# A change to a kernel

A Trainium2 kernel in Tile for eight cores. Each change is traced through the code before it is run; then its result is given, and at the end why.

## The inputs

From the reference program:

~~~python
kernel_name = 'mk_flamingo_gated_d1_seqx_r8_8a0301'
~~~

The reference program's inputs, by name, type and shape, before any split over the cores:

~~~text
x: bfloat16 [128, 64, 128]
ctx_1024: bfloat16 [128, 64, 128]
g_xattn: bfloat16 [1]
g_ffn: bfloat16 [1]
L0_xattn_W_q: bfloat16 [128, 128]
L0_xattn_b_q: bfloat16 [128]
L0_xattn_W_k: bfloat16 [128, 128]
L0_xattn_b_k: bfloat16 [128]
L0_xattn_W_v: bfloat16 [128, 128]
L0_xattn_b_v: bfloat16 [128]
L0_xattn_W_o: bfloat16 [128, 128]
L0_xattn_b_o: bfloat16 [128]
L0_ffn_w_red: bfloat16 [128, 16]
L0_ffn_wg: bfloat16 [8, 16]
L0_ffn_W1: bfloat16 [8, 128, 256]
L0_ffn_b1: bfloat16 [8, 256]
L0_ffn_W2: bfloat16 [8, 256, 128]
L0_ffn_b2: bfloat16 [8, 128]
~~~

## The kernel

This version passes the check below. Parts that the changes do not touch are left out, as marked.

~~~python
from concourse import mybir, masks
from concourse.libnrt import PhysicalAddress, get_dma_mask_from_physical, logical_to_physical_core_id
AF = mybir.ActivationFunctionType
OP = mybir.AluOpType
AX = mybir.AxisListType
BF = mybir.dt.bfloat16
FH = mybir.dt.float16
F32 = mybir.dt.float32
I32 = mybir.dt.int32
ET = mybir.EngineType
def input_shard_spec():
    s = (("core_a", "core_b", "hbm"), None, None)
    return {"x": s, "ctx_1024": s}
BIAS = {'S01': -4.73, 'F1': 11.75, 'R1': -8.61, 'S10': 3.02, 'S00': 13.11, 'F0': 23.99, 'S11': -4.24, 'M1': -9.13, 'W0': 1.6, 'M0': -2.74, 'R0': 0.29}
LAT = {"T": 0.21, "D": 0.14, "A": 0.17, "P": 0.13, "Y": 0.1}
OWN = {"T": 0.06, "D": 0.06, "A": 0.14, "P": 0.1, "Y": 0.0}
def list_schedule(ops, arrive, bias, free, buf):
    n = len(ops)
    preds = [dict() for _ in range(n)]
    succ = [[] for _ in range(n)]
    lastw, rd, users = {}, {}, {}
    for o in ops:
# ... lines 23 to 47 left out
    todo = set(range(n))
# ... lines 49 to 89 left out
    order = sorted(range(n), key=lambda i: (start[i], i))
    return order, eng_of, start, fin
def kernel(tc, ins, outs):
    nc = tc.nc
    V, S, P, T, SY = nc.vector, nc.scalar, nc.gpsimd, nc.tensor, nc.sync
    out = outs[0]
    A = lambda n: ins["L0_xattn_" + n]
    F = lambda n: ins["L0_ffn_" + n]
    rows = lambda h: h[:, :, :].rearrange("b s d -> (b s) d")
    of = rows(out)
    G8 = [list(range(8))]
    with tc.sbuf_pool(name="sb", bufs=1) as pool, tc.psum_pool(name="ps", bufs=1) as pp:
        n_t = [0]
        def sb(shape, dt, name=None):
            n_t[0] += 1
            return pool.tile(shape, dt, name=name or f"t{n_t[0]}")
        def psS():
            n_t[0] += 1
            return pp.tile([128, 2, 512], F32, name=f"s{n_t[0]}", tag="S", bufs=2)
        def psw(dt=F32):
            n_t[0] += 1
            return pp.tile([128, 512 if dt == F32 else 1024], dt, name=f"w{n_t[0]}", tag="w", bufs=3)
# ... lines 112 to 117 left out
        W1 = sb([128, 8, 256], FH, "W1")
        W1a = sb([128, 8, 256], BF, "W1a")
        W1r = sb([128, 8, 256], BF, "W1r")
        W2 = sb([128, 8, 2, 128], BF, "W2")
        b2 = sb([8, 128], BF, "b2")
# ... lines 123 to 128 left out
        SY.dma_start(out=x_sb[:, 0], in_=tok(ins["x"], 0))
        S.dma_start(out=c_sb[:, 0], in_=tok(ins["ctx_1024"], 0))
        SY.dma_start(out=Wq[:], in_=A("W_q")[:, :])
        S.dma_start(out=Wk[:], in_=A("W_k")[:, :])
        SY.dma_start(out=cols[:, 0:1], in_=cv(A("b_q")))
        S.dma_start(out=Wv[:], in_=A("W_v")[:, :])
        S.preload_act_table_set("natural_log_exp_and_others")
        SY.dma_start(out=x_sb[:, 1], in_=tok(ins["x"], 1))
        SY.dma_start(out=c_sb[:, 1], in_=tok(ins["ctx_1024"], 1))
        SY.dma_start(out=Wo[:], in_=A("W_o")[:, :])
        SY.dma_start(out=gg[:, 0:1], in_=bc1(ins["g_xattn"]))
        SY.dma_start(out=wg[:], in_=F("wg")[:, :])
        SY.dma_start(out=wred[:], in_=F("w_red")[:, :])
        SY.dma_start(out=cols[:, 1:2], in_=cv(A("b_v")))
        SY.dma_start(out=cols[:, 2:3], in_=cv(A("b_o")))
        SY.dma_start(out=gg[:, 1:2], in_=bc1(ins["g_ffn"]))
        P.memset(W1r[96:128].rearrange("p e h -> p (e h)").bitcast(F32), 0.0)
        SY.dma_start(out=W1a[0:127], in_=F("W1")[:, 0:127, :].rearrange("e c h -> c e h"))
        SY.dma_start(out=W1a[127:128], in_=F("b1")[:, :].unsqueeze(0))
        SY.dma_start(out=W1r[0:127], in_=F("W1")[:, 127:128, :].rearrange("e c h -> c e h").to_broadcast([127, 8, 256]))
        SY.dma_start(out=W2[:], in_=F("W2")[:, :, :].rearrange("e (k h) c -> h e k c", k=2))
        SY.dma_start(out=b2[:], in_=F("b2")[:, :])
        R128 = 128 ** 0.5
        E128 = 128e-5
        r8 = 8 ** -0.5
        idb = sb([128, 128], BF, "idb")
        idh = sb([128, 128], FH, "idh")
        idf = sb([128, 128], F32, "idf")
        cenb = sb([128, 128], BF, "cenb")
        RB = sb([128, 264], F32, "RB")
        pi = sb([128, 1], I32, "pi")
        mi = sb([128, 1], I32, "mi")
        WkM = sb([128, 2, 128], BF, "WkM")
        WqM = sb([128, 2, 128], FH, "WqM")
        qm = sb([128, 2], F32, "qm")
        qb = sb([128, 2], F32, "qb")
        V2 = sb([128, 16, 8, 18], FH, "V2")
        ones = sb([1, 512], FH, "ones")
        onec = sb([128, 1], BF, "onec")
        epsc = sb([128, 1], F32, "epsc")
        mhalf = sb([128, 4], F32, "mhalf")
        mone = sb([128, 2], F32, "mone")
        tg = sb([128, 2], F32, "tg")
        x2T = sb([128, 2, 512], FH, "x2T")
        xT = sb([128, 2, 512], BF, "xT")
        cT = sb([128, 2, 512], BF, "cT")
        xnT = sb([128, 2, 512], FH, "xnT")
        qe = sb([128, 2, 2, 512], FH, "qe")
        ke = sb([128, 2, 8, 2, 64], FH, "ke")
        rec = sb([128, 4, 32], F32, "rec")
        ctx = sb([128, 4, 2, 128], FH, "ctx")
        aT = sb([128, 2, 4, 8, 16], FH, "aT")
        Pt = [[sb([128, 2, 4, 2, 64], BF, f"P{q}_{r}") for r in range(2)] for q in range(4)]
        x1 = sb([128, 2, 4, 128], F32, "x1")
        xcT = sb([128, 2, 512], FH, "xcT")
        sqT = sb([128, 2, 512], BF, "sqT")
        sc = sb([128, 2, 4], F32, "sc")
        cat = sb([128, 2, 4, 8], FH, "cat")
        catT = sb([8, 2, 512], FH, "catT")
        mb = sb([128, 2, 8, 512], FH, "mb")
        xm = sb([128, 2, 8, 512], FH, "xm")
        gt = sb([128, 2, 8, 2, 512], FH, "gt")
        Gh = sb([128, 8], BF, "Gh")
        Gl = sb([128, 8], BF, "Gl")
        WoG = sb([128, 136], FH, "WoG")
        rw = sb([1, 264], FH, "rw")
        qev = qe[:].rearrange("c f h (t b q) -> c f h t b q", t=4, q=16)
        Wvv = Wv[:].rearrange("c (j e d) -> c e j d", e=2, d=8)
        ops = []
        PS = {}
        half = [0]
        stage = ["W"]
        def op(eng, fn, r=(), w=(), alloc=None):
            eng = eng if isinstance(eng, dict) else dict([eng])
            ops.append(dict(i=len(ops), eng=eng, fn=fn, r=tuple(r), w=tuple(w), alloc=alloc, half=half[0], stage=stage[0]))
        def dv(n, rate=1.0, sc=0):
            return ("D", (64 + n / rate + 58 * sc) / 960)
        def ac(n, sc=0):
            return ("A", 0.055 + n / 1200 + 0.093 * sc)
        def po(c):
            return ("P", c)
        pc = [0.00083]
        def pe(n, k=1):
            return ("T", k * max(n * pc[0], 0.034))
        def E(k):
            return {"D": V, "A": S, "P": P}[k]
        def cp(k, o, i):
            if k == "A":
                S.copy(out=o, in_=i)
            else:
                E(k).tensor_copy(out=o, in_=i)
        def ps(key, dt=F32):
            PS[key] = psw(dt)
            return PS[key]
        arrive = dict(x0=2.35, c0=2.7, Wq=2.9, Wk=3.0, bq=3.3, Wv=3.6, x1=3.9, c1=4.3, Wo=4.7, g0=5.0, wg=5.3, wred=5.7, bv=6.1, bo=6.4, g1=6.8, W1a=8.8, W1r=10.2, W2=12.5, b2=12.9)
        zt = sb([128, 256], BF, "zt")
        dump = pp.tile([64, 256], F32, name="dump", tag="dump", bufs=1)
        op(dv(128), lambda k: V.memset(zt[:].bitcast(F32), 0.0), w=["zt"])
        op(dv(32), lambda k: V.memset(idb[:], 0.0), w=["idb"])
        op(po(0.07), lambda k: P.iota(pi[:], pattern=[[0, 1]], base=0, channel_multiplier=1), w=["pi"])
        op(po(0.24), lambda k: masks.make_identity(nc, idb[:], nomemset=True), r=["idb"], w=["idb"])
        op(po(0.23), lambda k: P.tensor_copy(out=idh[:], in_=idb[:]), r=["idb"], w=["idh"])
        op(po(0.23), lambda k: P.tensor_copy(out=RB[:, 136:264], in_=idb[:]), r=["idb"], w=["idf"])
        op(po(0.3), lambda k: P.tensor_scalar(out=RB[:, 8:136], in0=idb[:], scalar1=1.0, scalar2=-1.0 / 128, op0=OP.mult, op1=OP.add), r=["idb"], w=["cenf"])
        op(po(1.2), lambda k: P.memset(V2[:].rearrange("p a b c -> p (a b c)").bitcast(F32), 0.0), w=["V2z"])
        op(po(0.45), lambda k: P.memset(V2[0:64, :, :, 8:9], 1.0), r=["V2z"], w=["V2o0"])
        op(po(0.45), lambda k: P.memset(V2[64:128, :, :, 17:18], 1.0), r=["V2z"], w=["V2o1"])
        op(po(0.9), lambda k: P.memset(x2T[96:128], 1.0), w=["x2T"])
        op(dv(512), lambda k: V.memset(ones[:], 1.0), w=["ones"])
        op(dv(1), lambda k: V.memset(onec[:], 1.0), w=["onec"])
        op(dv(1), lambda k: V.memset(epsc[:], E128), w=["epsc"])
        op(dv(1), lambda k: V.memset(mhalf[:], -0.5), w=["mhalf"])
        op(dv(1), lambda k: V.memset(mone[:], -1.0), w=["mone"])
        op(dv(1), lambda k: V.tensor_scalar(out=mi[:], in0=pi[:], scalar1=4, scalar2=1, op0=OP.logical_shift_right, op1=OP.bitwise_and), r=["pi"], w=["mi"])
        op(dv(1), lambda k: V.tensor_scalar(out=qm[:, 1:2], in0=mi[:], scalar1=r8, scalar2=None, op0=OP.mult), r=["mi"], w=["qm1"])
        op(dv(1), lambda k: V.tensor_scalar(out=qm[:, 0:1], in0=qm[:, 1:2], scalar1=-1.0, scalar2=r8, op0=OP.mult, op1=OP.add), r=["qm1"], w=["qm0"])
        op(po(0.35), lambda k: P.memset(WkM[:].rearrange("p e n -> p (e n)").bitcast(F32), 0.0), w=["WkMz"])
        op(po(0.35), lambda k: P.memset(WqM[:].rearrange("p e n -> p (e n)").bitcast(F32), 0.0), w=["WqMz"])
        for e in range(2):
            op({**dict([po(0.25)]), **dict([dv(64)])}, lambda k, e=e: E(k).tensor_copy(out=WkM[:, e].rearrange("p (g f d) -> p g f d", f=2, d=8)[:, :, e], in_=Wk[:].rearrange("p (g f d) -> p g f d", f=2, d=8)[:, :, e]), r=["Wk", "WkMz"], w=[f"Wk{e}"])
        op(dv(128, 4), lambda k: V.tensor_scalar(out=cenb[:], in0=idb[:], scalar1=-1.0 / 128, scalar2=None, op0=OP.add), r=["idb"], w=["cenb"])
        op(dv(2, 1, 1), lambda k: V.tensor_scalar(out=qb[:], in0=qm[:], scalar1=cols[:, 0:1], scalar2=None, op0=OP.mult), r=["qm0", "qm1", "bq"], w=["qb"])
        def fwqc(k):
            w = ps("wqc")
            T.matmul(w[:, 0:128], lhsT=cenb[:], rhs=Wq[:], start=True, stop=True)
        op(pe(128), fwqc, r=["cenb", "Wq"], w=["wqc"], alloc=("w", "wqc"))
        for e in range(2):
            op(dv(64), lambda k, e=e: V.tensor_scalar(out=WqM[:, e].rearrange("p (g f d) -> p g f d", f=2, d=16)[:, :, e], in0=PS["wqc"][:, 0:128].rearrange("p (g f d) -> p g f d", f=2, d=16)[:, :, e], scalar1=R128 * r8, scalar2=None, op0=OP.mult), r=["wqc", "WqMz"], w=[f"Wqc{e}"])
        ge = sb([128, 2], F32)
        op(po(0.2), lambda k: P.tensor_scalar(out=ge[:], in0=gg[:], scalar1=40.0, scalar2=None, op0=OP.min), r=["g0", "g1"], w=["ge"])
        op(ac(2), lambda k: S.activation(out=ge[:], in_=ge[:], func=AF.Exp, scale=2.0), r=["ge"], w=["ge"])
        op(po(0.2), lambda k: P.tensor_scalar(out=ge[:], in0=ge[:], scalar1=1.0, scalar2=None, op0=OP.add), r=["ge"], w=["ge"])
        op(po(0.7), lambda k: P.tensor_tensor(out=ge[:], in0=ge[:], in1=mone[:], op=OP.pow), r=["ge", "mone"], w=["ge"])
        op(po(0.2), lambda k: P.tensor_scalar(out=tg[:], in0=ge[:], scalar1=-2.0, scalar2=1.0, op0=OP.mult, op1=OP.add), r=["ge"], w=["tg"])
        sq8 = sb([8, 16], F32)
        ss8 = sb([8, 1], F32)
# ... lines 265 to 275 left out
        def f1(k):
            w = ps("pr1")
            T.matmul(w[0:16, 0:8], lhsT=wgn[:], rhs=RB[0:8, 136:144], start=True, stop=True)
        op(pe(32), f1, r=["wgn", "idf"], w=["pr1"], alloc=("w", "pr1"))
        op({**dict([ac(8)]), **dict([dv(8)])}, lambda k: cp(k, wgT[:], PS["pr1"][0:16, 0:8]), r=["pr1"], w=["wgT"])
        def f2(k):
            w = ps("pr2")
            T.matmul(w[0:16, 0:128], lhsT=wred[:], rhs=cenb[:], start=True, stop=True)
        op(pe(128), f2, r=["wred", "cenb"], w=["pr2"], alloc=("w", "pr2"))
        op({**dict([ac(128)]), **dict([dv(128)])}, lambda k: cp(k, wrT[:], PS["pr2"][0:16, 0:128]), r=["pr2"], w=["wrT"])
        def f3(k):
            w = ps("pr3", BF)
            T.transpose(out=w[:, 0:128], in_=Wo[:], identity=idb[:])
        op(pe(128), f3, r=["Wo", "idb"], w=["pr3"], alloc=("w", "pr3"))
        op({**dict([ac(128)]), **dict([dv(128, 2)])}, lambda k: cp(k, WoT[:], PS["pr3"][:, 0:128]), r=["pr3"], w=["WoT"])
        def f4(k):
            w = ps("pr4")
            T.matmul(w[:, 0:8], lhsT=wrT[:], rhs=wgT[:], start=True, stop=True, skip_group_check=True)
            T.matmul(w[:, 8:9], lhsT=Wo[:], rhs=cols[:, 1:2], start=False, stop=True, skip_group_check=True)
# ... lines 295 to 300 left out
        def f5(k):
            w = ps("pr5")
            T.matmul(w[:, 0:8], lhsT=WoT[:], rhs=Gh[:], start=True, stop=False, skip_group_check=True)
            T.matmul(w[:, 0:8], lhsT=WoT[:], rhs=Gl[:], start=False, stop=True, skip_group_check=True)
            T.matmul(w[:, 8:136], lhsT=WoT[:], rhs=cenb[:], start=False, stop=True, skip_group_check=True)
        op(pe(70, 3), f5, r=["WoT", "Gh", "Gl", "cenb"], w=["pr5"], alloc=("w", "pr5"))
        op({**dict([ac(136)]), **dict([dv(136)])}, lambda k: cp(k, WoG[:], PS["pr5"][:, 0:136]), r=["pr5"], w=["WoG"])
        def f6(k):
            w = ps("pr6")
            T.matmul(w[0:1, 0:264], lhsT=bc[:], rhs=RB[:], start=True, stop=True)
# ... lines 311 to 314 left out
        stage[0] = "F"
        def tr4(key, src, ident, dt):
            def f(k):
                w = ps(key, dt)
                for t in range(4):
                    T.transpose(out=w[:, t * 128:(t + 1) * 128], in_=src(t), identity=ident[:])
            return f
        perm = lambda a: a.rearrange("c (t b q) -> c b t q", t=4, q=16)
        for hf in range(2):
            H = str(hf)
# ... lines 325 to 339 left out
            def fb(k, r=r, H=H):
                w = ps("rB" + H)
                for t in range(4):
                    T.matmul(w[:, t * 128:(t + 1) * 128], lhsT=r[:, t:t + 1].to_broadcast([128, 128]), rhs=idh[:], start=(t == 0), stop=True, skip_group_check=True)
# ... lines 344 to 350 left out
                def fk(k, hf=hf, H=H, e=e):
                    w = ps(f"wk{H}{e}")
                    T.matmul(w[:], lhsT=WkM[:, e], rhs=cT[:, hf], start=True, stop=True)
# ... lines 354 to 356 left out
                def fq(k, hf=hf, H=H, e=e):
                    w = ps(f"wq{H}{e}")
                    T.matmul(w[:], lhsT=WqM[:, e], rhs=xnT[:, hf], start=True, stop=True)
                op(pe(512), fq, r=["xnT" + H, f"Wqc{e}"], w=[f"wq{H}{e}"], alloc=("w", f"wq{H}{e}"))
                def fqe(k, hf=hf, H=H, e=e):
                    i_ = PS[f"wq{H}{e}"][:]
                    if k == "A":
                        S.activation(out=qe[:, hf, e], in_=i_, func=AF.Identity, bias=qb[:, e:e + 1])
                    else:
                        V.tensor_scalar(out=qe[:, hf, e], in0=i_, scalar1=qb[:, e:e + 1], scalar2=None, op0=OP.add)
                op({**dict([ac(512, 1)]), **dict([dv(512, 1, 1)])}, fqe, r=[f"wq{H}{e}", "qb"], w=[f"qe{H}{e}"])
            for e in range(2):
                def fv(k, hf=hf, H=H, e=e):
                    w = ps(f"wv{H}{e}")
                    for b in range(8):
                        T.matmul(w[64 * e:64 * e + 64, b * 64:(b + 1) * 64], lhsT=cT[:, hf, b * 64:(b + 1) * 64], rhs=Wvv[:, e], start=(b == 0), stop=True, skip_group_check=True, tile_position=(0, 64 * e))
                op(pe(64, 8), fv, r=["cT" + H, "Wv"], w=[f"wv{H}{e}"], alloc=("w", f"wv{H}{e}"))
                def fve(k, hf=hf, H=H, e=e):
                    wv = PS[f"wv{H}{e}"][:].rearrange("p (b j d) -> p b j d", b=8, d=8)
                    cp(k, V2[64 * e:64 * e + 64, hf * 8:hf * 8 + 8, :, 9 * e:9 * e + 8], wv[64 * e:64 * e + 64])
                op({**dict([ac(512)]), **dict([dv(512)])}, fve, r=[f"wv{H}{e}", "V2z"], w=[f"V{H}{e}"])
            for qh in range(2):
                stage[0] = f"S{qh}"
                pc[0] = 0.00054
                qd = 2 * hf + qh
                Q = str(qd)
                for rp in range(2):
                    def fs(k, qd=qd, rp=rp, hf=hf, b0=qh * 4):
                        s = PS[f"s{qd}{rp}"] = psS()
                        for i in range(4):
                            for kk in range(2):
                                rg = rp * 2 + kk
                                sl = slice(32 * rg, 32 * rg + 32)
                                T.matmul(s[:, kk, i * 128:(i + 1) * 128], lhsT=ke[sl, hf, b0 + i].rearrange("c e n -> c (e n)"), rhs=qev[sl, hf, :, :, b0 + i], start=(i == 0), stop=True, skip_group_check=True, tile_position=(32 * rg, 0))
                    op(pe(128, 5), fs, r=[f"ke{H}0", f"ke{H}1", f"qe{H}0", f"qe{H}1"], w=[f"s{qd}{rp}"], alloc=("S", f"s{qd}{rp}"))
                    def fe(k, qd=qd, rp=rp):
                        S.activation(out=Pt[qd][rp][:].rearrange("p k b h q -> p (k b h q)"), in_=PS[f"s{qd}{rp}"][:].rearrange("p k n -> p (k n)"), func=AF.Exp)
                    op(ac(1024), fe, r=[f"s{qd}{rp}"], w=[f"P{qd}{rp}"])
                    def fp(k, qd=qd, rp=rp):
                        w = PS[f"wp{qd}"] if rp else ps(f"wp{qd}")
                        wv = w[:, 0:288].rearrange("p (a j n) -> p a j n", a=2, n=18)
                        for kk in range(2):
                            for hp in range(2):
                                j = (rp * 2 + kk) * 2 + hp
                                for i in range(4):
                                    po_ = 64 * (i % 2)
                                    T.matmul(wv[po_:po_ + 64, i // 2, j], lhsT=Pt[qd][rp][:, kk, i, hp], rhs=V2[:, qd * 4 + i, j], start=(rp + kk + hp == 0 and i < 2), stop=True, skip_group_check=True, tile_position=(0, po_))
                    op(pe(18, 16), fp, r=[f"P{qd}{rp}", f"V{H}0", f"V{H}1", "V2o0", "V2o1"] + ([f"wp{qd}"] if rp else []), w=[f"wp{qd}"], alloc=None if rp else ("w", f"wp{qd}"))
                op(("D", 0.27), lambda k, qd=qd: V.reciprocal(out=rec[:, qd], in_=PS[f"wp{qd}"][:, 0:288].rearrange("p (n d) -> p n d", d=9)[:, :, 8]), r=["wp" + Q], w=["rec" + Q])
                op(dv(256, 1, 1), lambda k, qd=qd: V.scalar_tensor_tensor(out=ctx[:, qd].rearrange("p a (n d) -> p (a n) d", d=8), in0=PS[f"wp{qd}"][:, 0:288].rearrange("p (n d) -> p n d", d=9)[:, :, 0:8], scalar=tg[:, 0:1], in1=rec[:, qd].unsqueeze(2).to_broadcast([128, 32, 8]), op0=OP.mult, op1=OP.mult), r=["wp" + Q, "rec" + Q, "tg"], w=["ctx" + Q])
                def ft(k, qd=qd):
                    w = ps(f"wt{qd}", FH)
                    for a in range(2):
                        T.transpose(out=w[:, a * 128:(a + 1) * 128], in_=ctx[:, qd, a], identity=idh[:])
                op(pe(128, 2), ft, r=["ctx" + Q, "idh"], w=["wt" + Q], alloc=("w", "wt" + Q))
                op({**dict([ac(256)]), **dict([dv(256, 2)])}, lambda k, qd=qd, hf=hf, b0=qh * 4: cp(k, aT[:, hf, :, b0:b0 + 4], PS[f"wt{qd}"][:, 0:256].rearrange("c (b t q) -> c t b q", t=4, q=16)), r=["wt" + Q], w=["aT" + Q])
        for hf in range(2):
            H = str(hf)
            half[0] = hf
            stage[0] = "R"
            aq = [f"aT{2 * hf}", f"aT{2 * hf + 1}"]
            aF = aT[:, hf].rearrange("c t b q -> c (t b q)")
            def fxc(k, hf=hf, H=H, aF=aF):
                w = ps("xc" + H)
                T.matmul(w[:], lhsT=cenb[:], rhs=xT[:, hf], start=True, stop=False)
                T.matmul(w[:], lhsT=rw[:, 8:136], rhs=ones[:], start=False, stop=False)
                T.matmul(w[:], lhsT=WoG[:, 8:136], rhs=aF, start=False, stop=True)
            op(pe(512, 3), fxc, r=["cenb", "xT" + H, "rw", "ones", "WoG"] + aq, w=["xc" + H], alloc=("w", "xc" + H))
            def fxe(k, hf=hf, H=H):
                if k == "A":
                    S.activation(out=xcT[:, hf], in_=PS["xc" + H][:], func=AF.Copy, scale=R128)
                else:
                    V.tensor_scalar(out=xcT[:, hf], in0=PS["xc" + H][:], scalar1=R128, scalar2=None, op0=OP.mult)
            op({**dict([ac(512)]), **dict([dv(512)])}, fxe, r=["xc" + H], w=["xcT" + H])
            op(dv(512, 2), lambda k, hf=hf: V.tensor_tensor(out=sqT[:, hf], in0=xcT[:, hf], in1=xcT[:, hf], op=OP.mult), r=["xcT" + H], w=["sqT" + H])
            def fl(k, hf=hf, H=H, aF=aF):
                l = ps("l" + H)
                for t in range(4):
                    T.matmul(l[:, t * 8:t * 8 + 8], lhsT=ones[:, 0:128], rhs=rw[:, 0:8], start=(t == 0), stop=False, skip_group_check=True)
                for t in range(4):
                    lx = xT[:, hf, t * 128:(t + 1) * 128]
                    T.matmul(l[:, t * 8:t * 8 + 8], lhsT=lx, rhs=Gh[:], start=False, stop=False, skip_group_check=True)
                    T.matmul(l[:, t * 8:t * 8 + 8], lhsT=lx, rhs=Gl[:], start=False, stop=False, skip_group_check=True)
                for t in range(4):
                    T.matmul(l[:, t * 8:t * 8 + 8], lhsT=aF[:, t * 128:(t + 1) * 128], rhs=WoG[:, 0:8], start=False, stop=True, skip_group_check=True)
            op(pe(8, 16), fl, r=["xT" + H, "rw", "ones", "Gh", "Gl", "WoG"] + aq, w=["l" + H], alloc=("w", "l" + H))
            def fvm(k, hf=hf, H=H):
                w = ps("vm" + H)
                for t in range(4):
                    T.matmul(w[:, t:t + 1], lhsT=sqT[:, hf, t * 128:(t + 1) * 128], rhs=onec[:], start=(t == 0), stop=True, skip_group_check=True)
            op(pe(8, 4), fvm, r=["sqT" + H, "onec"], w=["vm" + H], alloc=("w", "vm" + H))
            mx = sb([128, 4], F32)
            dl = sb([128, 4, 8], F32)
            r2 = sb([128, 4], F32)
            rh = sb([128, 4], FH)
            z = sb([128, 4], F32)
            mxb = mx[:].unsqueeze(2).to_broadcast([128, 4, 8])
            rb = r2[:].unsqueeze(2).to_broadcast([128, 4, 8])
            LL = lambda H=H: PS["l" + H][:, 0:32].rearrange("p (t e) -> p t e", e=8)
            op(dv(32), lambda k, mx=mx, LL=LL: V.tensor_reduce(out=mx[:], in_=LL(), axis=AX.X, op=OP.max), r=["l" + H], w=["mx" + H])
            op(dv(32), lambda k, mxb=mxb, LL=LL, hf=hf: V.tensor_tensor(out=cat[:, hf], in0=LL(), in1=mxb, op=OP.is_ge), r=["l" + H, "mx" + H], w=["cat" + H])
            def fwo(k, hf=hf, H=H):
                w = ps("wo" + H, FH)
                for t in range(4):
                    T.transpose(out=w[0:8, t * 128:(t + 1) * 128], in_=cat[:, hf, t], identity=idh[:])
            op(pe(128, 4), fwo, r=["cat" + H, "idh"], w=["wo" + H], alloc=("w", "wo" + H))
            op({**dict([ac(512)]), **dict([dv(512, 2)])}, lambda k, hf=hf, H=H: cp(k, catT[:, hf], PS["wo" + H][0:8, 0:512]), r=["wo" + H], w=["catT" + H])
            for e in range(8):
                op(("Y", 0.4) if e % 2 == 0 else po(0.55), lambda k, hf=hf, e=e: (SY if k == "Y" else P).dma_start(out=mb[:, hf, e], in_=catT[e:e + 1, hf].unsqueeze(1).to_broadcast([1, 128, 512])), r=["catT" + H], w=[f"mb{H}{e}"])
            op(dv(32), lambda k, dl=dl, mxb=mxb, LL=LL: V.tensor_tensor(out=dl[:], in0=LL(), in1=mxb, op=OP.subtract), r=["l" + H, "mx" + H], w=["dl" + H])
            if hf == 0:
                op(ac(4, 1), lambda k, r2=r2, H=H: S.activation(out=r2[:], in_=PS["vm" + H][:, 0:4], func=AF.Ln, scale=1.0 / 128, bias=epsc[:]), r=["vm" + H, "epsc"], w=["lr" + H])
                op(ac(4), lambda k, r2=r2, rh=rh: S.activation(out=rh[:], in_=r2[:], func=AF.Exp, scale=-0.5), r=["lr" + H], w=["rh" + H])
                op(ac(4), lambda k, r2=r2, rh=rh: S.activation(out=r2[:], in_=r2[:], func=AF.Exp, scale=-0.5), r=["lr" + H, "rh" + H], w=["r2" + H])
            else:
                op(dv(4), lambda k, r2=r2, H=H: V.tensor_scalar(out=r2[:], in0=PS["vm" + H][:, 0:4], scalar1=1.0 / 128, scalar2=E128, op0=OP.mult, op1=OP.add), r=["vm" + H], w=["lr" + H])
                op(po(1.1), lambda k, r2=r2: P.tensor_tensor(out=r2[:], in0=r2[:], in1=mhalf[:], op=OP.pow), r=["lr" + H, "mhalf"], w=["r2" + H])
                op(dv(4), lambda k, r2=r2, rh=rh: V.tensor_copy(out=rh[:], in_=r2[:]), r=["r2" + H], w=["rh" + H])
            def fb2(k, rh=rh, H=H):
                w = ps("rC" + H)
                for t in range(4):
                    T.matmul(w[:, t * 128:(t + 1) * 128], lhsT=rh[:, t:t + 1].to_broadcast([128, 128]), rhs=idh[:], start=(t == 0), stop=True, skip_group_check=True)
            op(pe(128, 4), fb2, r=["rh" + H, "idh"], w=["rC" + H], alloc=("w", "rC" + H))
            op(dv(512), lambda k, hf=hf, H=H: V.tensor_tensor(out=x2T[0:127, hf], in0=xcT[0:127, hf], in1=PS["rC" + H][0:127], op=OP.mult), r=["xcT" + H, "rC" + H, "x2T"], w=["x2T" + H])
            def fx1(k, hf=hf, H=H, aF=aF):
                w = ps("x1_" + H)
                T.matmul(w[:], lhsT=idb[:], rhs=x_sb[:, hf].rearrange("p t d -> p (t d)"), start=True, stop=False, skip_group_check=True)
                T.matmul(w[:], lhsT=ones[:, 0:128], rhs=rw[:, 136:264].unsqueeze(1).to_broadcast([1, 4, 128]), start=False, stop=False, skip_group_check=True)
                for t in range(4):
                    T.matmul(w[:, t * 128:(t + 1) * 128], lhsT=aF[:, t * 128:(t + 1) * 128], rhs=Wo[:], start=False, stop=True, skip_group_check=True)
            op(pe(512, 3), fx1, r=["x" + H, "idb", "rw", "ones", "Wo"] + aq, w=["x1_" + H], alloc=("w", "x1_" + H))
            op({**dict([ac(512)]), **dict([dv(512)])}, lambda k, hf=hf, H=H: cp(k, x1[:, hf].rearrange("p t d -> p (t d)"), PS["x1_" + H][:]), r=["x1_" + H], w=["x1" + H])
            op(dv(32), lambda k, dl=dl, rb=rb: V.tensor_tensor(out=dl[:], in0=dl[:], in1=rb, op=OP.mult), r=["dl" + H, "r2" + H], w=["dl" + H])
            if hf == 0:
                op(ac(32), lambda k, dl=dl: S.activation(out=dl[:], in_=dl[:], func=AF.Exp, scale=R128), r=["dl" + H], w=["dl" + H])
                op(("A", 1.3), lambda k: S.preload_act_table(AF.Gelu), r=[f"P{q}{p}" for q in range(4) for p in range(2)] + ["rh0", "r20", "dl0"], w=["gelu"])
            else:
                th = sb([128, 4, 8], F32)
                op(ac(32), lambda k, dl=dl, th=th: S.activation(out=th[:], in_=dl[:], func=AF.Tanh, scale=0.5 * R128), r=["dl" + H, "gelu"], w=["th" + H])
                op(dv(32), lambda k, dl=dl, th=th: V.tensor_scalar(out=dl[:], in0=th[:], scalar1=-1.0, scalar2=1.0, op0=OP.mult, op1=OP.add), r=["th" + H], w=["dl" + H])
                op(("D", 0.35), lambda k, dl=dl: V.reciprocal(out=dl[:], in_=dl[:]), r=["dl" + H], w=["dl" + H])
                op(dv(32), lambda k, dl=dl, th=th: V.scalar_tensor_tensor(out=dl[:], in0=th[:], scalar=1.0, in1=dl[:], op0=OP.add, op1=OP.mult), r=["dl" + H, "th" + H], w=["dl" + H])
            op(dv(32), lambda k, dl=dl, z=z: V.tensor_reduce(out=z[:], in_=dl[:], axis=AX.X, op=OP.add), r=["dl" + H], w=["z" + H])
            op(dv(32), lambda k, z=z: V.reciprocal(out=z[:], in_=z[:]), r=["z" + H], w=["z" + H])
            op(dv(4, 1, 1), lambda k, z=z, hf=hf: V.tensor_scalar(out=sc[:, hf], in0=z[:], scalar1=tg[:, 1:2], scalar2=None, op0=OP.mult), r=["z" + H, "tg"], w=["sc" + H])
        pc[0] = 0.00052
        for hf in range(2):
            H = str(hf)
            half[0] = hf
            stage[0] = "M"
            for e in range(8):
                op(dv(512, 2), lambda k, hf=hf, e=e: V.tensor_tensor(out=xm[:, hf, e], in0=x2T[:, hf], in1=mb[:, hf, e], op=OP.mult), r=["x2T" + H, "x2T", f"mb{H}{e}"], w=[f"xm{H}{e}"])
                def fu(k, hf=hf, e=e, H=H):
                    h = PS[f"h{H}{e}"] = psS()
                    for c in range(2):
                        T.matmul(h[:, c], lhsT=W1[:, e, c * 128:(c + 1) * 128], rhs=xm[:, hf, e], start=True, stop=True)
                op(pe(512, 2), fu, r=[f"xm{H}{e}", f"W1_{e}"], w=[f"h{H}{e}"], alloc=("S", f"h{H}{e}"))
                op(ac(1024), lambda k, hf=hf, e=e, H=H: S.activation(out=gt[:, hf, e], in_=PS[f"h{H}{e}"][:], func=AF.Gelu), r=[f"h{H}{e}", "gelu"], w=[f"g{H}{e}"])
                def fd(k, hf=hf, e=e, H=H):
                    o = ps("o" + H) if e == 0 else PS["o" + H]
                    for c in range(2):
                        for t in range(4):
                            T.matmul(o[:, t * 128:(t + 1) * 128], lhsT=gt[:, hf, e, c, t * 128:(t + 1) * 128], rhs=W2[:, e, c], start=(e + c + t == 0), stop=False, skip_group_check=True)
                op(pe(128, 8), fd, r=[f"g{H}{e}", "W2"] + (["o" + H] if e else []), w=["o" + H], alloc=("w", "o" + H) if e == 0 else None)
            def ff(k, hf=hf, H=H):
                for t in range(4):
                    T.matmul(PS["o" + H][:, t * 128:(t + 1) * 128], lhsT=catT[0:8, hf, t * 128:(t + 1) * 128], rhs=b2[:], start=False, stop=True, skip_group_check=True)
            op(pe(128, 4), ff, r=["catT" + H, "b2", "o" + H], w=["o" + H])
            for t in range(4):
                op(dv(128, 1, 1), lambda k, hf=hf, H=H, t=t: V.scalar_tensor_tensor(out=y[hf][:, t], in0=PS["o" + H][:, t * 128:(t + 1) * 128], scalar=sc[:, hf, t:t + 1], in1=x1[:, hf, t], op0=OP.mult, op1=OP.add), r=["o" + H, "sc" + H, "x1" + H], w=[f"y{H}{t}"])
        def bias(o):
            return BIAS.get(o["stage"] + str(o["half"]), 0.0)
        order, eng_of, start, fin = list_schedule(ops, arrive, bias, dict(T=0.0, D=0.0, A=1.4, P=1.0, Y=9.0), dict(w=3, S=2))
        users = {k: {o["i"] for o in ops if k in o["w"]} for k in ("y00", "y01", "y02", "y03")}
        cut = max(order.index(i) for i in users["y00"] | users["y01"] | users["y02"] | users["y03"]) + 1
        parts = [order[:cut], order[cut:]]
        fill, last = {}, 0.5
        for i in order:
            if eng_of[i] == "T":
                fill[i] = max(0, int((start[i] - last - 0.1) / (0.215 if start[i] < 5.0 else 0.135)))
                last = fin[i]
        def run(part):
            with tc.manual_schedule(engines={ET.PE, ET.DVE, ET.Activation, ET.Pool}):
                for i in part:
                    for _ in range(fill.get(i, 0)):
                        T.matmul(dump[:], lhsT=zt[:, 0:64], rhs=zt[:], start=True, stop=True, skip_group_check=True)
                    ops[i]["fn"](eng_of[i])
        with tc.collective(replica_groups=G8, shared_outs=[land[c][r][:] for c in range(2) for r in range(1, 8)], sems=14) as cc:
            for hf in range(2):
                run(parts[hf])
                for arm in tc.SwitchCoreId([ET.Pool, ET.SP]):
                    r = arm.logical % 8
                    if r:
                        dst = logical_to_physical_core_id(arm.logical - r)
                        pa = PhysicalAddress.from_phys(dst, node_id=arm.node_id_4)
                        mask = get_dma_mask_from_physical(arm.pa.phys, dst)
                        cc.remote_dma(land[hf][r][:], y[hf][:], remote_sem=cc.sems[hf * 7 + r - 1], pid=pa.pnc, routing_id=pa.rid, dma_engine_mask=mask)
                    else:
                        ot = lambda q: of[q * 1024 + hf * 512:q * 1024 + (hf + 1) * 512, :].rearrange("(p t) d -> p t d", t=4)
                        SY.dma_start(out=ot(0), in_=y[hf][:])
                        if hf == 0:
                            cc.wait_entry_barrier(synchronizes=[land[c][q][:] for c in range(2) for q in range(1, 8)])
                        for q in range(1, 8):
                            m = get_dma_mask_from_physical(logical_to_physical_core_id(arm.logical + q), arm.pa.phys)
                            cc.wait_inc(cc.sems[hf * 7 + q - 1], bin(m).count("1"), acquire=[land[hf][q][:]])
                            SY.dma_start(out=ot(q), in_=land[hf][q][:])
~~~

## The check

Each version is built for the chip and then run in the instruction-level simulator with its race detector on. The run must end, and the outputs must be finite and agree with the reference within bounds. A version can fail by a data race, a semaphore race, a deadlock, NaN or inf, wrong values, a read of memory that it has not written, or a refusal by the build. The simulator fills memory that was never written with NaN and refuses most reads of bytes that still belong to an earlier tile. Tile gives a tile its slot at its first write; tiles of one tag take their slots in the order in which the code first writes them, while other ready work may be reordered; a deadlock over slots is found when the kernel is built.

## Change 1, to the kernel above

~~~diff
--- before.py
+++ after.py
@@ -198,9 +198,9 @@
         PS = {}
         half = [0]
         stage = ["W"]
-        def op(eng, fn, r=(), w=(), alloc=None):
+        def op(eng, fn, r=(), w=(), alloc=None, redo=None, bank=False):
             eng = eng if isinstance(eng, dict) else dict([eng])
-            ops.append(dict(i=len(ops), eng=eng, fn=fn, r=tuple(r), w=tuple(w), alloc=alloc, half=half[0], stage=stage[0]))
+            ops.append(dict(i=len(ops), eng=eng, fn=fn, r=tuple(r), w=tuple(w), alloc=alloc, half=half[0], stage=stage[0], redo=redo or fn, bank=bank))
         def dv(n, rate=1.0, sc=0):
             return ("D", (64 + n / rate + 58 * sc) / 960)
         def ac(n, sc=0):
@@ -217,12 +217,16 @@
                 S.copy(out=o, in_=i)
             else:
                 E(k).tensor_copy(out=o, in_=i)
+        live = [None]
         def ps(key, dt=F32):
-            PS[key] = psw(dt)
+            if live[0] is None:
+                PS[key] = psw(dt)
+            elif key not in live[0]:
+                PS[key] = dump if dt == F32 else dump[:].bitcast(dt)
             return PS[key]
         arrive = dict(x0=2.35, c0=2.7, Wq=2.9, Wk=3.0, bq=3.3, Wv=3.6, x1=3.9, c1=4.3, Wo=4.7, g0=5.0, wg=5.3, wred=5.7, bv=6.1, bo=6.4, g1=6.8, W1a=8.8, W1r=10.2, W2=12.5, b2=12.9)
         zt = sb([128, 256], BF, "zt")
-        dump = pp.tile([64, 256], F32, name="dump", tag="dump", bufs=1)
+        dump = pp.tile([128, 512], F32, name="dump", tag="dump", bufs=1)
         op(dv(128), lambda k: V.memset(zt[:].bitcast(F32), 0.0), w=["zt"])
         op(dv(32), lambda k: V.memset(idb[:], 0.0), w=["idb"])
         op(po(0.07), lambda k: P.iota(pi[:], pattern=[[0, 1]], base=0, channel_multiplier=1), w=["pi"])
@@ -410,6 +414,25 @@
                         T.transpose(out=w[:, a * 128:(a + 1) * 128], in_=ctx[:, qd, a], identity=idh[:])
                 op(pe(128, 2), ft, r=["ctx" + Q, "idh"], w=["wt" + Q], alloc=("w", "wt" + Q))
                 op({**dict([ac(256)]), **dict([dv(256, 2)])}, lambda k, qd=qd, hf=hf, b0=qh * 4: cp(k, aT[:, hf, :, b0:b0 + 4], PS[f"wt{qd}"][:, 0:256].rearrange("c (b t q) -> c t b q", t=4, q=16)), r=["wt" + Q], w=["aT" + Q])
+        flag = sb([1, 1], I32, "flag")
+        g1 = sb([128, 128], BF)
+        g2 = sb([128, 128], BF)
+        stage[0] = "G"
+        recv = rec[:].rearrange("p a n -> p (a n)")
+        rk = [f"rec{q}" for q in range(4)]
+        op(po(0.25), lambda k: P.tensor_scalar(out=g1[:], in0=recv, scalar1=1e30, scalar2=None, op0=OP.is_le), r=rk, w=["g1"])
+        op(po(0.25), lambda k: P.tensor_scalar(out=g2[:], in0=recv, scalar1=1e-30, scalar2=None, op0=OP.is_ge), r=rk, w=["g2"])
+        op(po(0.25), lambda k: P.tensor_tensor(out=g1[:], in0=g1[:], in1=g2[:], op=OP.mult), r=["g1", "g2"], w=["gz"])
+        def fg(k):
+            w = ps("fl")
+            T.matmul(w[0:1, 0:128], lhsT=onec[:], rhs=g1[:], start=True, stop=True)
+        op(pe(128), fg, r=["gz", "onec"], w=["fl"], alloc=("w", "fl"))
+        op(dv(128), lambda k: V.tensor_reduce(out=flag[:], in_=PS["fl"][0:1, 0:128], axis=AX.X, op=OP.min), r=["fl"], w=["flag"])
+        def mbx(hf, e):
+            def f(k):
+                T.matmul(dump[:], lhsT=idh[0:8, e:e + 1].to_broadcast([8, 128]), rhs=catT[:, hf], start=True, stop=True)
+                V.tensor_copy(out=mb[:, hf, e], in_=dump[:])
+            return f
         for hf in range(2):
             H = str(hf)
             half[0] = hf
@@ -462,12 +485,17 @@
             op(pe(128, 4), fwo, r=["cat" + H, "idh"], w=["wo" + H], alloc=("w", "wo" + H))
             op({**dict([ac(512)]), **dict([dv(512, 2)])}, lambda k, hf=hf, H=H: cp(k, catT[:, hf], PS["wo" + H][0:8, 0:512]), r=["wo" + H], w=["catT" + H])
             for e in range(8):
-                op(("Y", 0.4) if e % 2 == 0 else po(0.55), lambda k, hf=hf, e=e: (SY if k == "Y" else P).dma_start(out=mb[:, hf, e], in_=catT[e:e + 1, hf].unsqueeze(1).to_broadcast([1, 128, 512])), r=["catT" + H], w=[f"mb{H}{e}"])
+                op(("Y", 0.4) if e % 2 == 0 else po(0.55), lambda k, hf=hf, e=e: (SY if k == "Y" else P).dma_start(out=mb[:, hf, e], in_=catT[e:e + 1, hf].unsqueeze(1).to_broadcast([1, 128, 512])), r=["catT" + H], w=[f"mb{H}{e}"], bank=True, redo=mbx(hf, e))
             op(dv(32), lambda k, dl=dl, mxb=mxb, LL=LL: V.tensor_tensor(out=dl[:], in0=LL(), in1=mxb, op=OP.subtract), r=["l" + H, "mx" + H], w=["dl" + H])
+            def fln(k, r2=r2, H=H):
+                V.tensor_scalar(out=r2[:], in0=PS["vm" + H][:, 0:4], scalar1=1.0 / 128, scalar2=E128, op0=OP.mult, op1=OP.add)
+            def frs(k, r2=r2, rh=rh):
+                P.tensor_tensor(out=r2[:], in0=r2[:], in1=mhalf[:], op=OP.pow)
+                V.tensor_copy(out=rh[:], in_=r2[:])
             if hf == 0:
-                op(ac(4, 1), lambda k, r2=r2, H=H: S.activation(out=r2[:], in_=PS["vm" + H][:, 0:4], func=AF.Ln, scale=1.0 / 128, bias=epsc[:]), r=["vm" + H, "epsc"], w=["lr" + H])
-                op(ac(4), lambda k, r2=r2, rh=rh: S.activation(out=rh[:], in_=r2[:], func=AF.Exp, scale=-0.5), r=["lr" + H], w=["rh" + H])
-                op(ac(4), lambda k, r2=r2, rh=rh: S.activation(out=r2[:], in_=r2[:], func=AF.Exp, scale=-0.5), r=["lr" + H, "rh" + H], w=["r2" + H])
+                op(ac(4, 1), lambda k, r2=r2, H=H: S.activation(out=r2[:], in_=PS["vm" + H][:, 0:4], func=AF.Ln, scale=1.0 / 128, bias=epsc[:]), r=["vm" + H, "epsc"], w=["lr" + H], redo=fln)
+                op(ac(4), lambda k, r2=r2, rh=rh: S.activation(out=rh[:], in_=r2[:], func=AF.Exp, scale=-0.5), r=["lr" + H], w=["rh" + H], redo=frs)
+                op(ac(4), lambda k, r2=r2, rh=rh: S.activation(out=r2[:], in_=r2[:], func=AF.Exp, scale=-0.5), r=["lr" + H, "rh" + H], w=["r2" + H], redo=lambda k: None)
             else:
                 op(dv(4), lambda k, r2=r2, H=H: V.tensor_scalar(out=r2[:], in0=PS["vm" + H][:, 0:4], scalar1=1.0 / 128, scalar2=E128, op0=OP.mult, op1=OP.add), r=["vm" + H], w=["lr" + H])
                 op(po(1.1), lambda k, r2=r2: P.tensor_tensor(out=r2[:], in0=r2[:], in1=mhalf[:], op=OP.pow), r=["lr" + H, "mhalf"], w=["r2" + H])
@@ -487,11 +515,16 @@
             op(pe(512, 3), fx1, r=["x" + H, "idb", "rw", "ones", "Wo"] + aq, w=["x1_" + H], alloc=("w", "x1_" + H))
             op({**dict([ac(512)]), **dict([dv(512)])}, lambda k, hf=hf, H=H: cp(k, x1[:, hf].rearrange("p t d -> p (t d)"), PS["x1_" + H][:]), r=["x1_" + H], w=["x1" + H])
             op(dv(32), lambda k, dl=dl, rb=rb: V.tensor_tensor(out=dl[:], in0=dl[:], in1=rb, op=OP.mult), r=["dl" + H, "r2" + H], w=["dl" + H])
+            th = sb([128, 4, 8], F32)
+            def fsg(k, dl=dl, th=th):
+                S.activation(out=th[:], in_=dl[:], func=AF.Tanh, scale=0.5 * R128)
+                V.tensor_scalar(out=dl[:], in0=th[:], scalar1=-1.0, scalar2=1.0, op0=OP.mult, op1=OP.add)
+                V.reciprocal(out=dl[:], in_=dl[:])
+                V.scalar_tensor_tensor(out=dl[:], in0=th[:], scalar=1.0, in1=dl[:], op0=OP.add, op1=OP.mult)
             if hf == 0:
-                op(ac(32), lambda k, dl=dl: S.activation(out=dl[:], in_=dl[:], func=AF.Exp, scale=R128), r=["dl" + H], w=["dl" + H])
-                op(("A", 1.3), lambda k: S.preload_act_table(AF.Gelu), r=[f"P{q}{p}" for q in range(4) for p in range(2)] + ["rh0", "r20", "dl0"], w=["gelu"])
+                op(ac(32), lambda k, dl=dl: S.activation(out=dl[:], in_=dl[:], func=AF.Exp, scale=R128), r=["dl" + H], w=["dl" + H], redo=fsg)
+                op(("A", 1.3), lambda k: S.preload_act_table(AF.Gelu), r=[f"P{q}{p}" for q in range(4) for p in range(2)] + ["rh0", "r20", "dl0"], w=["gelu"], redo=lambda k: None)
             else:
-                th = sb([128, 4, 8], F32)
                 op(ac(32), lambda k, dl=dl, th=th: S.activation(out=th[:], in_=dl[:], func=AF.Tanh, scale=0.5 * R128), r=["dl" + H, "gelu"], w=["th" + H])
                 op(dv(32), lambda k, dl=dl, th=th: V.tensor_scalar(out=dl[:], in0=th[:], scalar1=-1.0, scalar2=1.0, op0=OP.mult, op1=OP.add), r=["th" + H], w=["dl" + H])
                 op(("D", 0.35), lambda k, dl=dl: V.reciprocal(out=dl[:], in_=dl[:]), r=["dl" + H], w=["dl" + H])
@@ -510,25 +543,116 @@
                     h = PS[f"h{H}{e}"] = psS()
                     for c in range(2):
                         T.matmul(h[:, c], lhsT=W1[:, e, c * 128:(c + 1) * 128], rhs=xm[:, hf, e], start=True, stop=True)
-                op(pe(512, 2), fu, r=[f"xm{H}{e}", f"W1_{e}"], w=[f"h{H}{e}"], alloc=("S", f"h{H}{e}"))
-                op(ac(1024), lambda k, hf=hf, e=e, H=H: S.activation(out=gt[:, hf, e], in_=PS[f"h{H}{e}"][:], func=AF.Gelu), r=[f"h{H}{e}", "gelu"], w=[f"g{H}{e}"])
+                def fur(k, hf=hf, e=e, H=H):
+                    if f"h{H}{e}" in live[0]:
+                        h = PS[f"h{H}{e}"]
+                        for c in range(2):
+                            T.matmul(h[:, c], lhsT=W1[:, e, c * 128:(c + 1) * 128], rhs=xm[:, hf, e], start=True, stop=True)
+                        return
+                    for c in range(2):
+                        T.matmul(dump[:], lhsT=W1[:, e, c * 128:(c + 1) * 128], rhs=xm[:, hf, e], start=True, stop=True)
+                        S.activation(out=gt[:, hf, e, c], in_=dump[:], func=AF.Gelu)
+                op(pe(512, 2), fu, r=[f"xm{H}{e}", f"W1_{e}"], w=[f"h{H}{e}"], alloc=("S", f"h{H}{e}"), redo=fur, bank=True)
+                op(ac(1024), lambda k, hf=hf, e=e, H=H: S.activation(out=gt[:, hf, e], in_=PS[f"h{H}{e}"][:], func=AF.Gelu), r=[f"h{H}{e}", "gelu"], w=[f"g{H}{e}"], redo=lambda k: None)
                 def fd(k, hf=hf, e=e, H=H):
                     o = ps("o" + H) if e == 0 else PS["o" + H]
                     for c in range(2):
                         for t in range(4):
                             T.matmul(o[:, t * 128:(t + 1) * 128], lhsT=gt[:, hf, e, c, t * 128:(t + 1) * 128], rhs=W2[:, e, c], start=(e + c + t == 0), stop=False, skip_group_check=True)
-                op(pe(128, 8), fd, r=[f"g{H}{e}", "W2"] + (["o" + H] if e else []), w=["o" + H], alloc=("w", "o" + H) if e == 0 else None)
+                def fdr(k, fd=fd, hf=hf, e=e, H=H):
+                    if "o" + H in live[0]:
+                        fd(k)
+                        return
+                    PS["o" + H] = oacc
+                    for c in range(2):
+                        for t in range(4):
+                            T.matmul(dump[:, t * 128:(t + 1) * 128], lhsT=gt[:, hf, e, c, t * 128:(t + 1) * 128], rhs=W2[:, e, c], start=(c + t == 0), stop=True, skip_group_check=True)
+                    if e == 0:
+                        V.tensor_copy(out=oacc[:], in_=dump[:])
+                    else:
+                        V.tensor_tensor(out=oacc[:], in0=oacc[:], in1=dump[:], op=OP.add)
+                op(pe(128, 8), fd, r=[f"g{H}{e}", "W2"] + (["o" + H] if e else []), w=["o" + H], alloc=("w", "o" + H) if e == 0 else None, redo=fdr, bank=True)
             def ff(k, hf=hf, H=H):
                 for t in range(4):
                     T.matmul(PS["o" + H][:, t * 128:(t + 1) * 128], lhsT=catT[0:8, hf, t * 128:(t + 1) * 128], rhs=b2[:], start=False, stop=True, skip_group_check=True)
-            op(pe(128, 4), ff, r=["catT" + H, "b2", "o" + H], w=["o" + H])
+            def ffr(k, ff=ff, hf=hf, H=H):
+                if "o" + H in live[0]:
+                    ff(k)
+                    return
+                for t in range(4):
+                    T.matmul(dump[:, t * 128:(t + 1) * 128], lhsT=catT[0:8, hf, t * 128:(t + 1) * 128], rhs=b2[:], start=(t == 0), stop=True, skip_group_check=True)
+                V.tensor_tensor(out=oacc[:], in0=oacc[:], in1=dump[:], op=OP.add)
+            op(pe(128, 4), ff, r=["catT" + H, "b2", "o" + H], w=["o" + H], redo=ffr, bank=True)
             for t in range(4):
                 op(dv(128, 1, 1), lambda k, hf=hf, H=H, t=t: V.scalar_tensor_tensor(out=y[hf][:, t], in0=PS["o" + H][:, t * 128:(t + 1) * 128], scalar=sc[:, hf, t:t + 1], in1=x1[:, hf, t], op0=OP.mult, op1=OP.add), r=["o" + H, "sc" + H, "x1" + H], w=[f"y{H}{t}"])
+        oacc = sb([128, 512], F32, "oacc")
+        ebase = sb([128, 512], F32, "ebase")
+        qs = sb([128, 2, 64], FH, "qs")
+        sx = sb([128, 512], F32, "sx")
+        smax = sb([128, 8], F32, "smax")
+        sp = sb([128, 512], BF, "sp")
+        def redo(part, rest):
+            later = set()
+            for i in rest:
+                later |= set(ops[i]["r"]) | set(ops[i]["w"])
+            live[0] = {ops[i]["alloc"][1] for i in part if ops[i]["alloc"] and ops[i]["alloc"][1] in later}
+            V.memset(ebase[:], 2.718281828459045)
+            for qd in range(4):
+                hf, b0 = qd // 2, 4 * (qd % 2)
+                for i in range(4):
+                    V.tensor_copy(out=qs[:].rearrange("p h (t q) -> p h t q", t=4), in_=qev[:, hf, :, :, b0 + i])
+                    for rg in range(4):
+                        sl = slice(32 * rg, 32 * rg + 32)
+                        T.matmul(dump[:, rg * 128:(rg + 1) * 128], lhsT=qs[sl].rearrange("p h n -> p (h n)"), rhs=ke[sl, hf, b0 + i].rearrange("c e n -> c (e n)"), start=(rg == 0), stop=True, skip_group_check=True, tile_position=(32 * rg, 0))
+                    dv3 = dump[:].rearrange("p (a n) -> p a n", n=64)
+                    V.tensor_reduce(out=smax[:], in_=dv3, axis=AX.X, op=OP.max)
+                    V.tensor_tensor(out=sx[:].rearrange("p (a n) -> p a n", n=64), in0=dv3, in1=smax[:].unsqueeze(2).to_broadcast([128, 8, 64]), op=OP.subtract)
+                    P.tensor_tensor(out=sx[:], in0=ebase[:], in1=sx[:], op=OP.pow)
+                    V.tensor_copy(out=sp[:], in_=sx[:])
+                    db = dump[:].bitcast(BF)
+                    for rg in range(4):
+                        T.transpose(out=db[:, rg * 128:(rg + 1) * 128], in_=sp[:, rg * 128:(rg + 1) * 128], identity=idb[:])
+                    for rg in range(4):
+                        V.tensor_copy(out=Pt[qd][rg // 2][:, rg % 2, i].rearrange("p h q -> p (h q)"), in_=db[:, rg * 128:(rg + 1) * 128])
+                for o in ops:
+                    if o["stage"][0] == "S" and o["w"][0] in (f"wp{qd}", f"rec{qd}", f"ctx{qd}", f"wt{qd}", f"aT{qd}"):
+                        o["fn"]("D")
+            todo = [i for i in sorted(part) if ops[i]["stage"] in ("R", "M")]
+            wr, pred = {}, {}
+            rds = {}
+            for i in todo:
+                pred[i] = {wr[k] for k in ops[i]["r"] + ops[i]["w"] if k in wr} | {j for k in ops[i]["w"] for j in rds.get(k, ()) if j != i}
+                for k in ops[i]["r"]:
+                    rds.setdefault(k, set()).add(i)
+                for k in ops[i]["w"]:
+                    wr[k] = i
+                    rds[k] = set()
+            done, opened = set(), None
+            while len(done) < len(todo):
+                pick = None
+                for i in todo:
+                    if i in done or not pred[i] <= done:
+                        continue
+                    o = ops[i]
+                    own = o["alloc"] and not o["bank"] and o["alloc"][1] not in live[0]
+                    if not own and not o["bank"]:
+                        pick = i
+                        break
+                    if opened is None and pick is None:
+                        pick = i
+                o = ops[pick]
+                if o["alloc"] and not o["bank"] and o["alloc"][1] not in live[0]:
+                    opened = o["alloc"][1]
+                o["redo"]("D" if "D" in o["eng"] else "")
+                done.add(pick)
+                if opened and all(i in done for i in todo if opened in ops[i]["r"] + ops[i]["w"]):
+                    opened = None
+            live[0] = None
         def bias(o):
             return BIAS.get(o["stage"] + str(o["half"]), 0.0)
         order, eng_of, start, fin = list_schedule(ops, arrive, bias, dict(T=0.0, D=0.0, A=1.4, P=1.0, Y=9.0), dict(w=3, S=2))
-        users = {k: {o["i"] for o in ops if k in o["w"]} for k in ("y00", "y01", "y02", "y03")}
-        cut = max(order.index(i) for i in users["y00"] | users["y01"] | users["y02"] | users["y03"]) + 1
+        users = {k: {o["i"] for o in ops if k in o["w"]} for k in ("y00", "y01", "y02", "y03", "flag")}
+        cut = max(order.index(i) for i in users["y00"] | users["y01"] | users["y02"] | users["y03"] | users["flag"]) + 1
         parts = [order[:cut], order[cut:]]
         fill, last = {}, 0.5
         for i in order:
@@ -539,11 +663,15 @@
             with tc.manual_schedule(engines={ET.PE, ET.DVE, ET.Activation, ET.Pool}):
                 for i in part:
                     for _ in range(fill.get(i, 0)):
-                        T.matmul(dump[:], lhsT=zt[:, 0:64], rhs=zt[:], start=True, stop=True, skip_group_check=True)
+                        T.matmul(dump[0:64, 0:256], lhsT=zt[:, 0:64], rhs=zt[:], start=True, stop=True, skip_group_check=True)
                     ops[i]["fn"](eng_of[i])
         with tc.collective(replica_groups=G8, shared_outs=[land[c][r][:] for c in range(2) for r in range(1, 8)], sems=14) as cc:
             for hf in range(2):
                 run(parts[hf])
+                if hf == 0:
+                    fv = nc.values_load(flag[:], engines={ET.PE, ET.DVE, ET.Activation, ET.Pool}, skip_runtime_bounds_check_because="only compared")
+                    with tc.If(fv != 1, preferred_fallthrough_block=False):
+                        redo(*parts)
                 for arm in tc.SwitchCoreId([ET.Pool, ET.SP]):
                     r = arm.logical % 8
                     if r:
~~~

### Trace

1. The diff, in order.
- `op` gains `redo` and `bank`.
- `ps` returns `dump` (or a bitcast of it) for a key not in `live[0]`, once `live[0]` is set.
- `dump` grows from [64, 256] to [128, 512] F32.
- Stage "G" is new: `g1`, `g2`, PSUM key `fl` (tag w), and `flag`.
- `mbx` broadcasts `catT` rows by matmul through `dump`.
- `fln`, `frs` and `fsg` are replacements for the half-0 Ln/Exp steps. `th` moves above the branch.
- `fur`, `fdr` and `ffr` are MLP replacements through `dump` and `oacc`.
- `oacc`, `ebase`, `qs`, `sx`, `smax` and `sp` are new SBUF tiles. `redo(part, rest)` recomputes scores and then stages R and M.
- `cut` also covers `flag`. The fill matmuls are sliced to `dump[0:64, 0:256]`.
- After part 0, `values_load` reads `flag`, and `tc.If(fv != 1)` wraps `redo(*parts)`.

2. PSUM space. Tag S is 2 slots of 2 x 2 KiB, so 4 banks. Tag w is 3 banks. `dump` at 512 F32 is 2 KiB, one bank. 4 + 3 + 1 = 8, which fits exactly. `w` in BF is 1024 x 2 B = 2 KiB, and the `dump` bitcast has the same width.

3. SBUF growth per partition. `oacc`, `ebase` and `sx` are 2048 B each, `sp` 1024, `qs` 256, `g1` and `g2` 256 each, `smax` 32, plus the small `flag` and one more small `th`. That is about 8 KiB. The large printed tiles (`gt` 32 KiB, `mb` and `xm` 16 KiB each, `Pt` 16 KiB, the weights) stay far from 208 KiB.

4. Is the block taken? `g1` is 1 where rec <= 1e30, `g2` is 1 where rec >= 1e-30, and their product goes to `g1`. Then `T.matmul(w[0:1, 0:128], lhsT=onec[:], rhs=g1[:])` sums over 128 partitions. With healthy reciprocals each of the 128 columns is 128.0. The min over columns is 128, stored as I32. `fv != 1` is 128 != 1, true. If one column had one bad entry it would be 127, still true. So the redo block runs on healthy data on every core. Its correctness matters, not just its buildability.

5. Does `flag` exist before the load? `cut` includes its writer, so `run(parts[0])` holds it. `onec` is bf16 ones and `g1` is bf16 0/1, so the sum is exact.

6. Liveness in `ps`. `live[0]` holds keys allocated in part 0 that the rest still names. y00..y03 are in part 0, so `o0` is not live. `o1`, if opened, is live because y1x comes later. A live `h1e` has its Gelu in the rest, so `fur` writes the held tile and returns. That closes.

7. Score recompute, qd=0, i=0. `qs` takes `qev[:, 0, :, :, 0]`, shape [128, 2, 4, 16], read as [128, 2, 64]. The four matmuls give [(h q), (e n)] in columns rg*128. Reducing over n=64 gives `smax` [128, 8]. Pow on Pool uses `ebase` and `sx`, both SBUF, both [128, 512]. Transposing each 128 x 128 block gives [(e n), (h q)], copied to `Pt[qd][rg // 2][:, rg % 2, i]`. Original: rg = rp*2+kk, partitions (e n), columns (h, t q). The layouts agree. Is subtracting a maximum per (row, e) safe? V2's ones columns 8 and 17 normalise each e on its own, so it cancels. Arithmetic is right at qd=3, i=3 also (hf=1, b=7).

8. How do those four matmuls meet PSUM? The line is `T.matmul(dump[:, rg * 128:(rg + 1) * 128], lhsT=qs[sl]..., rhs=ke[sl, ...], start=(rg == 0), ..., tile_position=(32 * rg, 0))`. For rg=0,1,2,3 the row tiles start at 0, 32, 64 and 96. Outputs are columns 0-127, 128-255, 256-383 and 384-511 of one 2 KiB bank, partitions 0-127, so all four quadrants. In the original `fs`, `s[:, kk, ...]` gives rg=0 bank 0 and rg=1 bank 1 of one S tile, and rp=1 takes another S tile. Each row tile owned a bank.

9. Is queue order enough between them? The Trainium skill's PSUM page states that different row tiles may not access one PSUM bank at the same time, that the ISA does not restrict it and software must synchronise them, and that two such TensorE writes into one bank x quadrant raise the collision error, at 4 or more fp32 columns each. Here each writes 128 columns. The skill's TensorE page states that K=32 row-tiled matmuls overlap, starting about 4 ns apart. Disjoint columns do not help, since the bank is the unit. Between the matmuls there is only `sl = slice(...)`; no other engine's instruction stands between them. The automatic dependencies leave two TensorE instructions with queue order only, and that does not cover row tiles. No line closes this.

10. Column tiles in `fp`: positions (0, 0) and (0, 64) write partitions 0-63 and 64-127 of one bank, disjoint partitions, which the same page permits. `start` for i=0 and i=1 clears different quadrants. Fine with `dump` as target.

11. Picking order in `redo`. Key `l0` opens `dump`; readers mx0, cat0 and dl0 are neither own nor bank, so they are picked first, and then `opened` clears. xc0 to xcT0, vm0 to lr0, wo0 to catT0, rC0 to x2T0 and x1_0 to x10 behave alike. Bank ops wait for `opened is None`. No cycle appears.

12. `mbx`: identity column e over K=8 selects row e of `catT`, as the DMA did. `fdr`: `start=(c + t == 0)`; c=0 overwrites cleared columns and c=1 adds. `oacc` is copied at e=0 and added after. `fsg`: (1+tanh(a/2))/(1-tanh(a/2)) = exp(a). `frs` reads `mhalf`; whether its memset falls before the cut depends on list_schedule, partly left out.

13. Weighing. The redo block is entered on every core with flag 128, and its first matmul group puts four row tiles into one bank with nothing but queue order between them, repeated 16 times. That is met before any R or M recompute. Values would otherwise agree. The forecast is a PSUM bank conflict reported as a race; the remaining doubt is whether the simulator treats back-to-back row tiles as concurrent.

Verdict before the run: it fails with a data race (chance of passing: 24 in 100).

### Result

The version failed with a data race.

~~~text
concourse.bass_interp.WorkerRaceCondition: Worker process crashed during simulation: 1 (exit code 1), 2 (exit code 1), 3 (exit code 1), 4 (exit code 1), 5 (exit code 1), 6 (exit code 1), 7 (exit code 1), 8 (exit code 1)
Worker 1 raised bass_rust.PsumBankConflict: PSUM bank conflict (core 0): PE WRITE(dump_204) and the earlier PE WRITE(dump_204) both use PSUM bank 0, partitions 0-31, and nothing orders them: the earlier instruction is PE instruction #915 and engine PE is only synchronized with PE instructions through #893. PSUM collision: two Tensor Engine matmuls from different row tiles (stationary operands at SBUF partitions 0 and 32, tiling mode 32x128) write the same PSUM bank quadrant (partitions 0-127 and 0-127) without ordering. The PE array runs different row tiles of one tiling mode concurrently; on  [cut]
Prior Instruction I-982 :  PE Matmult out=[dt.float32@dump_204_set:[[512, 128], [1, 128]]] in=[dt.float16@ke_178_set:[[2048, 32], [1, 128]], dt.float16@qs_238_set:[[128, 32], [1, 128]]] start_tensor_calc=True stop_tensor_calc=True tile_size=(32, 128) tile_position=(0, 0) ldweights=False  layer=timed_kernel
Current Instruction I-983 :  PE Matmult out=[dt.float32@dump_204_set+128:[[512, 128], [1, 128]]] in=[dt.float16@ke_178_set+65536:[[2048, 32], [1, 128]], dt.float16@qs_238_set+4096:[[128, 32], [1, 128]]] start_tensor_calc=False stop_tensor_calc=True tile_size=(32, 128) tile_position=(32, 0) ldweights=False  layer=timed_kernel
Prior Instruction Traceback:
File "kernel.py", line 674, in kernel
redo(*parts)
File "kernel.py", line 606, in redo
T.matmul(dump[:, rg * 128:(rg + 1) * 128], lhsT=qs[sl].rearrange("p h n -> p (h n)"), rhs=ke[sl, hf, b0 + i].rearrange("c e n -> c (e n)"), start=(rg == 0), stop=True, skip_group_check=True, tile_position=(32 * rg, 0))
~~~

## Trying a fix

Steps 8 and 9 found it: I-982 and I-983 are the rg=0 and rg=1 matmuls, row tiles 0 and 32, both in `dump_204`'s bank 0, with PE synchronized only through #893, before #915. The repair tried here puts a wait between all four row tiles.

~~~diff
--- before.py
+++ after.py
@@ -605,5 +605,6 @@
                         sl = slice(32 * rg, 32 * rg + 32)
                         T.matmul(dump[:, rg * 128:(rg + 1) * 128], lhsT=qs[sl].rearrange("p h n -> p (h n)"), rhs=ke[sl, hf, b0 + i].rearrange("c e n -> c (e n)"), start=(rg == 0), stop=True, skip_group_check=True, tile_position=(32 * rg, 0))
-                    dv3 = dump[:].rearrange("p (a n) -> p a n", n=64)
+                        V.tensor_copy(out=sx[:, rg * 128:(rg + 1) * 128], in_=dump[:, rg * 128:(rg + 1) * 128])
+                    dv3 = sx[:].rearrange("p (a n) -> p a n", n=64)
                     V.tensor_reduce(out=smax[:], in_=dv3, axis=AX.X, op=OP.max)
                     V.tensor_tensor(out=sx[:].rearrange("p (a n) -> p a n", n=64), in0=dv3, in1=smax[:].unsqueeze(2).to_broadcast([128, 8, 64]), op=OP.subtract)
~~~

Each Vector copy waits for its row tile's matmul, and the next matmul waits for that copy, because both engines touch one bank. The last copy also orders the transposes. `sx` already exists, so no space is added, and the subtraction in place keeps its access pattern. The rest of `redo` now runs for the first time: whether `mhalf` is written before the cut, and whether the recomputed values stay within bounds, remain the open risks. Chance of passing: 69 in 100.

The patched version passed the check.

The run confirms that a Vector read of `dump` between row tiles orders them, and that `redo`, entered as step 4 shows, ends within bounds; it was not run on a chip. The patch cures the fault. It gives up the overlap of the four row tiles and adds four copies per pass of the `i` loop. Another place to mend is the guard `fv != 1`: a healthy `flag` is 128, so the fallback runs on healthy data too. The patch leaves that as it is.

## Why change 1 failed

The deciding rule is in the Trainium skill's PSUM page: TensorE matmuls from different row tiles may not write one bank quadrant at the same time, and software must order them. In the kernel before the change, `fs` keeps the row tiles of its score matmuls apart: `kk` 0 and 1 use separate banks of an S tile, and each `rp` takes its own `psS()` tile. A chip would be harmed: the same page reports error 1004 for such writes of 4 or more fp32 columns.

The trace in hindsight. The trace's forecast was right, and steps 8 and 9 decided it. The failing run settles the doubt in step 13: the simulator treats back-to-back row tiles as concurrent.

Step 12 left the `mhalf` memset to `list_schedule`, partly left out. Step 6's "y1x comes later" depends on the same unseen order; that `o0` is not live follows from `cut`, if no op of the rest names it. The patched version passed with both unchanged.

To carry over. When row-tiled matmuls of one tiling mode (different `tile_position` rows) are redirected into a single scratch PSUM tile, check that row tiles sharing a bank quadrant are ordered by an explicit drain or a wait, such as the one that another engine's dependent read between them brings, or give each row tile its own bank; disjoint columns and TensorE queue order do not suffice.
